# A change to a kernel

A Trainium2 kernel in raw Bass for eight cores. Each change is traced through the code before it is run; then its result is given, and at the end why.

## The inputs

From the reference program:

~~~python
kernel_name = 'mk_vit_tower_d1_tok_img4096_r4_a9e5e8'
~~~

The reference program's inputs, by name, type and shape, before any split over the cores:

~~~text
x: float32 [32, 64, 64, 2]
L0_tok_A_abslog: float32 [64, 64]
L0_tok_A_phase: float32 [64, 64]
L0_attn_Wq: float32 [1024, 4096]
L0_attn_Wk: float32 [1024, 1024]
L0_attn_Wv: float32 [1024, 1024]
L0_attn_Wo: float32 [4096, 1024]
L0_ffn_gate_w: float32 [8, 1024]
L0_ffn_base_w: float32 [1024, 1024]
L0_ffn_base_b: float32 [1024]
L0_ffn_lora_A: float32 [8, 16, 1024]
L0_ffn_lora_B: float32 [8, 1024, 16]
~~~

## The kernel

This version passes the check below. Parts that the changes do not touch are left out, as marked.

~~~python
from contextlib import ExitStack
import numpy as np
import concourse.bass as bass
from concourse import mybir
F32 = mybir.dt.float32
F16 = mybir.dt.float16
BF16 = mybir.dt.bfloat16
ALU = mybir.AluOpType
ACT = mybir.ActivationFunctionType
X = mybir.AxisListType.X
CORES = 8
P = 128
BATCH, POS, NST = 32, 64, 64
SEQS = BATCH // CORES
HID = 1024
HALF = HID // 2
TOK = SEQS * POS
TILES = TOK // P
KC = HID // P
HEADS, KVH, DH = 32, 8, 128
GRP = HEADS // KVH
H2 = GRP // 2
QW, KVW = GRP * DH, 2 * DH
GW = QW + KVW
STEPS = KVH * TILES
NE, RANK = 8, 16
ER = NE * RANK
AGW = ER + NE
PARTS = (F16, BF16)
# ... lines 30 to 32 left out
BIG = 1e30
COARSE = 16
FINE = HID // COARSE
HH = P // NST
HJ = POS // HH
CHUNK = 8
CHUNKS = HJ // CHUNK
MC = COARSE + 1
MAGIC = 12582912.0
PI = float(np.pi)
# ... lines 43 to 56 stand in the diff
WO_RING = 6
WO_LAG = 4
WO_EARLY = 3
def wo_slot(m):
    return m % WO_EARLY if m < 3 * WO_EARLY else m % (2 * WO_EARLY)
# ... lines 62 to 64 left out
WO_TAIL = {(0, "kvB"): [(0, 0), (0, 1)], (0, "t"): [(1, 0)], (0, "pt"): [(1, 1)], (0, "s"): [(2, 0), (2, 1)],
           (1, "v"): [(3, 0)], (1, "pt"): [(3, 1)]}
# ... lines 67 to 69 left out
def constants():
    p = np.arange(P)
    pos = p % POS
    inv = (1.0 / (np.float32(10000.0) ** (2.0 * np.arange(DH // 2, dtype=np.float32) / np.float32(DH)))).astype(np.float32)
    fr = pos[:, None].astype(np.float32) * inv[None, :]
    causal = pos[:, None] >= np.arange(POS)[None, :]
    s, t = p[:, None], p[None, :]
    mid = POS // 2 - 1
    cum = ((s % POS <= t % POS) * 1.0 - (s % POS <= mid) * 1.0) * (s // POS == t // POS) / 16.0
    mult = [FINE * a for a in range(COARSE)] + [1] + list(range(FINE))
    return {
        "ident": np.eye(P, dtype=np.float32),
        "rope": (np.sqrt(SCORE) * np.concatenate([np.cos(fr), np.sin(fr), -np.sin(fr)], axis=1)).astype(np.float32),
        "masks": np.concatenate([np.where(causal, 0.0, -BIG), (pos[:, None] <= np.arange(POS)[None, :]) * 1.0], axis=1).astype(np.float32),
        "cum": cum.astype(np.float32),
        "mult": np.broadcast_to(np.array(mult, np.float32), (P, len(mult))).copy(),
        "before": np.broadcast_to((np.arange(NE)[None, :] < np.arange(NE)[:, None]).astype(np.float32).reshape(1, NE * NE), (P, NE * NE)).copy(),
# ... lines 87 to 89 left out
class Region:
    def __init__(self, tensor, words):
        self.tensor, self.words, self.used = tensor, words, 0
    def take(self, *shape, dt=F32):
        n = int(np.prod(shape))
        w = n if dt == F32 else n // 2
        assert self.used + w <= self.words, (self.used, w, self.words)
        flat = self.tensor[:, self.used:self.used + w]
        self.used += w
        if dt != F32:
            flat = flat.bitcast(dt)
        names = "abcde"[:len(shape)]
        return flat.rearrange(f"p ({' '.join(names)}) -> p {' '.join(names)}", **dict(zip(names, shape)))
def positive(eng, sem, value):
    if value > 0:
        eng.wait_ge(sem, value)
def tokens_stage(nc, io, m):
    sem = m.sem
    params_in, mult_in, c_in = sem("params_in"), sem("mult_in"), sem("c_in")
    dec_arg, coarse_turns, fine_turns, mags, dec_done, coarse_trig, fine_trig = (sem("t_" + n) for n in
        ("dec_arg", "coarse_turns", "fine_turns", "mags", "dec_done", "coarse_trig", "fine_trig"))
    link, coeffs, coarse_done, fine_re, fine_im, g_pool, g_re, g_im = (sem("t_" + n) for n in
        ("link", "coeffs", "coarse_done", "fine_re", "fine_im", "g_pool", "g_re", "g_im"))
    h_done = sem("h_done")
    m.h_copied = [sem(f"h_copied{hh}") for hh in range(HH)]
    A = Region(m.work, m.work_words)
    params, cs = A.take(2, HJ), A.take(2, HJ, SEQS)
    mult = A.take(MC + FINE)
    u, small = A.take(HJ), A.take(11, HJ)
    t1, c1, d1, s1 = (A.take(HJ, MC) for _ in range(4))
    pre, pim = (A.take(HJ, COARSE) for _ in range(2))
    t2, c2, d2, s2 = (A.take(HJ, FINE) for _ in range(4))
    prod, cf = A.take(2, HJ, SEQS), A.take(2, HJ, SEQS)
    B = Region(m.base, m.base_words)
    gre, gim = (B.take(HJ, SEQS, COARSE) for _ in range(2))
    q1, q2, q3, q4 = (B.take(CHUNK, SEQS, COARSE) for _ in range(4))
    own = lambda hh: slice(hh * NST, (hh + 1) * NST)
    pH = [[m.bank[CHUNKS * hh + q][own(hh)].rearrange("p (j c a) -> p j c a", j=CHUNK, c=SEQS) for q in range(CHUNKS)] for hh in range(HH)]
    chunk = lambda q: slice(q * CHUNK, (q + 1) * CHUNK)
    mf = mult[:, MC:MC + FINE].unsqueeze(1).broadcast_to([P, CHUNK, FINE])
    mc = mult[:, 0:MC].unsqueeze(1).broadcast_to([P, HJ, MC])
    la, ph = params[:, 0, :], params[:, 1, :]
    by_fine = lambda x, q: x[:, chunk(q)].unsqueeze(2).broadcast_to([P, CHUNK, FINE])
    by_coarse = lambda x: x.unsqueeze(2).broadcast_to([P, HJ, MC])
# ... lines 134 to 137 left out
    def sync(sp):
        sp.dma_start(params.rearrange("p a j -> p (a j)"), io["params"]).then_inc(params_in, 16)
        sp.dma_start(cs.rearrange("p r j c -> p (r j c)"), io["x"]).then_inc(c_in, 16)
# ... lines 141 to 160 left out
    def tensor(pe):
        for q in range(CHUNKS):
# ... lines 163 to 166 left out
            for jj in range(CHUNK):
                j = q * CHUNK + jj
                for i, (w, e) in enumerate(((gre, c2), (gim, s2))):
                    for hh in range(HH):
                        last = nc.tensor.matmul(pH[hh][q][:, jj].rearrange("p c a -> p (c a)"), e[own(hh), j, :],
                                                w[own(hh), j].rearrange("p c a -> p (c a)"), start=(i == 0), stop=(i == 1),
                                                skip_group_check=True)
# ... lines 174 to 197 left out
    def copy(act, q, hh):
        act.wait_ge(h_done, q + 1)
        dst, src = copied(q, hh)
        nc.scalar.activation(dst, src, ACT.Copy).then_inc(m.h_copied[hh], 1)
    def copy_dve(dve, q, hh):
        dve.wait_ge(h_done, q + 1)
        dst, src = copied(q, hh)
        nc.vector.tensor_copy(dst, src).then_inc(m.h_copied[hh], 1)
    def vector(dve):
        v = nc.vector
        count = [0]
# ... lines 209 to 214 left out
        def reduced(t, k, angle, by, signal):
# ... lines 216 to 218 left out
            v.scalar_tensor_tensor(f(t), f(k), MAGIC, f(t), ALU.subtract, ALU.subtract).then_inc(signal, 1)
# ... lines 220 to 225 left out
        def factor(q):
# ... lines 227 to 229 left out
            v.tensor_tensor(gre[:, chunk(q)], q1, q2, ALU.subtract).then_inc(g_re, 1)
# ... lines 231 to 233 left out
            v.scalar_tensor_tensor(f(gim[:, chunk(q)]), f(q3), -1.0, f(q4), ALU.mult, ALU.subtract).then_inc(g_im, 1)
# ... lines 235 to 267 left out
        v.tensor_tensor(cf[:, 0], cf[:, 0], prod[:, 0], ALU.subtract).then_inc(link, 1)
        count[0] += 1
        v.tensor_tensor(cf[:, 1], cf[:, 1], prod[:, 1], ALU.add).then_inc(coeffs, 1)
# ... lines 271 to 281 left out
def norm_stage(nc, io, m):
    sem = m.sem
    rows_done, stats, var_ready, sd_ready, rs_ready, shift_ready, x_t, x_hi, x_lo = (sem("n_" + n) for n in
        ("rows_done", "stats", "var_ready", "sd_ready", "rs_ready", "shift_ready", "x_t", "x_hi", "x_lo"))
    xn_ready = [sem(f"n_xn_ready{t}") for t in range(TILES)]
    kept_rows = [sem(f"kept{t}") for t in range(TILES)]
# ... lines 288 to 291 left out
    xn = B.take(TILES, HID)
# ... lines 293 to 295 left out
    R = [m.bank[4 + i] for i in range(4)]
    pX = [[m.bank[2 * t + j][:].rearrange("p (c n) -> p c n", c=4) for j in range(2)] for t in range(TILES)]
    half = lambda j: slice(j * HALF, (j + 1) * HALF)
    def rows(pe):
        for hh in range(HH):
            pe.wait_ge(m.h_copied[hh], CHUNKS)
        for a in range(COARSE):
            last = nc.tensor.transpose(R[a // TURNS][:, (a % TURNS) * P:(a % TURNS + 1) * P], m.hT[:, a, :], m.ident[:])
            if a % TURNS == TURNS - 1:
                last.then_inc(rows_done, 1)
# ... lines 306 to 309 left out
    def keep(act, t, i):
        act.wait_ge(rows_done, i + 1)
        dst, src = kept(t, i)
        nc.scalar.activation(dst, src, ACT.Copy).then_inc(kept_rows[t], 1)
# ... lines 314 to 327 left out
    def normalise(dve):
# ... lines 329 to 334 left out
        for j in range(2):
            v.tensor_scalar(xn[:, 0, half(j)], m.ht[:, 0, half(j)], mv[:, 0, 0:1], rs[:, 0, :], ALU.subtract, ALU.mult).then_inc(xn_ready[0], 1)
# ... lines 337 to 340 left out
    def transposes(pe):
        for j in range(2):
            for t in range(TILES):
                pe.wait_ge(xn_ready[t], j + 1)
                for c in range(4 * j, 4 * j + 4):
                    last = nc.tensor.transpose(pX[t][j][:, c % 4, :], xn[:, t, c * P:(c + 1) * P], m.ident[:])
# ... lines 347 to 351 left out
    def high(act, j):
        for t in range(TILES):
            act.wait_ge(x_t, TILES * j + t + 1)
            nc.scalar.activation(columns(m.xh, t, j), features(t, j), ACT.Copy).then_inc(x_hi, 1)
    def low(dve, j):
        for t in range(TILES):
            dve.wait_ge(x_hi, TILES * j + t + 1)
            nc.vector.tensor_tensor(columns(m.xl, t, j), features(t, j), columns(m.xh, t, j), ALU.subtract).then_inc(x_lo, 1)
    return dict(rows=rows, keep=keep, moments=moments, variances=variances, root=root,
                normalise=normalise, normalise_act=normalise_act, transposes=transposes,
                high=high, low=low)
# ... lines 363 to 369 stand in the diff
        if piece[0] == "w":
            _, g, i = piece
            dst = [m.Wg[g % 2][x][:, 2 * i:2 * i + 2, :].rearrange("p k n -> p (k n)") for x in range(2)]
            src = io["wqkv"][g, :, 2 * i * GW:(2 * i + 2) * GW]
        elif piece[0] == "base":
            c = piece[1]
            dst, src = [m.BT[x][:, c, :] for x in range(2)], io["base"][c]
        elif piece == "ag":
            dst, src = [m.AG[x].rearrange("p k n -> p (k n)") for x in range(2)], io["ag"]
        else:
# ... lines 380 to 387 stand in the diff
        eng.dma_start(staged, src).then_inc(w_in[k % STAGE], 16)
    def high(act, k):
        staged, dst, _ = parts(k)
        act.wait_ge(w_in[k % STAGE], 16 * (k // STAGE + 1))
        if PIECES[k][0] == "w":
            positive(act, m.q_done, (PIECES[k][1] - 1) * TILES)
        nc.scalar.activation(dst[0], staged, ACT.Copy).then_inc(w_high, 1)
# ... lines 395 to 405 stand in the diff
    sem = m.sem
    wo_in = [sem(f"wo_in{i}") for i in range(2 * WO_EARLY)]
    wo_high, wo_low = sem("wo_high"), sem("wo_low")
    m.wo_used = sem("wo_used")
    N = 2 * HID
    D = Region(m.work, m.work_words)
    m.late = D.take(WO_EARLY, N)
    m.late_words = D.used
    early = Region(m.stage, STAGE * SLOT).take(WO_EARLY, N)
# ... lines 415 to 417 left out
    m.WoS = [[halves[i // per].take(N, dt=dt) for dt in PARTS] for i in range(WO_RING)]
    def low_done(eng, x):
        eng.wait_ge(wo_low, x + 1)
    def load(eng, x):
        slot, before = wo_slot(x), wo_before(x)
        if before is not None:
            low_done(eng, before)
        elif slot < WO_EARLY:
            m.weights_split(eng, len(PIECES))
        else:
            eng.wait_ge(m.o_copied, STEPS)
        turn = sum(wo_slot(y) == slot for y in range(x))
        eng.dma_start(slots[slot].rearrange("p (i n) -> p i n", i=2), io["wo"][x]).then_inc(wo_in[slot], 16)
    def high(act, x):
        slot = wo_slot(x)
        act.wait_ge(wo_in[slot], 16 * sum(wo_slot(y) == slot for y in range(x + 1)))
        if x < WO_RING:
            act.wait_ge(m.q_done, STEPS - TILES if x < per else STEPS)
        else:
            act.wait_ge(m.wo_used, x - WO_RING + 1)
        nc.scalar.activation(m.WoS[x % WO_RING][0], slots[slot], ACT.Copy).then_inc(wo_high, 1)
    def low(dve, x):
        slot, part = wo_slot(x), m.WoS[x % WO_RING]
        dve.wait_ge(wo_high, x + 1)
        nc.vector.tensor_tensor(part[1], slots[slot], part[0], ALU.subtract).then_inc(wo_low, 1)
    return dict(load=load, high=high, low=low, low_done=low_done)
def attention_stage(nc, io, m):
    sem, bank = m.sem, m.bank
    ident, rope, masks, cum, xh, xl = m.ident, m.rope, m.masks, m.cum, m.xh, m.xl
    W = Region(m.work, m.work_words)
    KV = W.take(2, TILES, KVW)
    K, V = KV[:, :, :, 0:DH], KV[:, :, :, DH:KVW]
    kx, gate, Ek, eGn = (W.take(TILES, DH) for _ in range(4))
    eG, KR, KD = (W.take(2, TILES, DH) for _ in range(3))
    kt1, kt2 = (W.take(TILES, 2, DH // 2) for _ in range(2))
    qnb, qsum, qrs = (W.take(2, GRP) for _ in range(3))
    knb, ksum, krs = (W.take(TILES) for _ in range(3))
# ... lines 455 to 469 stand in the diff
    kv_done, kv_copied, q_done = sem("kv_done"), sem("kv_copied"), sem("q_done")
    qmax_ready, q_read, qexp_done, q_roped, qrs_ready, q_decayed = (sem(n) for n in
        ("qmax_ready", "q_read", "qexp_done", "q_roped", "qrs_ready", "q_decayed"))
    kmax_ready, kexp_done, k_terms, k_roped, krs_ready, k_decayed = (sem(n) for n in
# ... lines 474 to 487 stand in the diff
            for name, lag in (odd if n % 2 else even):
                if lag is None:
                    if n // TILES < KVH:
                        fns[name](n // TILES)
                elif 0 <= n - lag < STEPS:
                    fns[name](n - lag, (n - lag) % 2)
                beside(n, name)
    def constants_low(pool):
        pool.wait_ge(m.ident_in, 16)
        nc.gpsimd.tensor_copy(m.identb[:], ident[:]).then_inc(mask_ready, 1)
        pool.wait_ge(m.consts_in, 48)
        nc.gpsimd.tensor_copy(m.maskb[:], masks[:, 0, :]).then_inc(mask_ready, 1)
    def tensor(pe, beside):
        mm = nc.tensor.matmul
        def project(out, g, t, cols, chunks):
            tok = slice(t * P, (t + 1) * P)
            for c in chunks:
                wv = [m.Wg[g % 2][i][:, c, cols] for i in range(2)]
                mm(out, xh[:, c, tok], wv[0], start=(c == 0), stop=False, skip_group_check=True)
# ... lines 507 to 527 stand in the diff
            pe.wait_ge(q_decayed, n + 1)
            pe.wait_ge(k_roped, g + 1)
# ... lines 530 to 536 stand in the diff
            for h in range(GRP):
                nc.tensor.transpose(TQ[:, h, :], QR[:, p, h, :], ident[:])
            for h in range(GRP):
                last = nc.tensor.transpose(TE[:, h, :], QD[:, p, h, :], ident[:])
            last.then_inc(t_done, 1)
        def q(n, p, chunks):
            return project(QP[p][:], n // TILES, n % TILES, slice(0, QW), chunks)
        def q_first(n, p):
            if n >= 2:
                pe.wait_ge(q_read, n - 1)
                pe.wait_ge(qexp_done, n - 1)
            q(n, p, range(KC // 2))
        def q_fifth(n, p):
            q(n, p, [KC // 2])
        def q_sixth(n, p):
            q(n, p, [KC // 2 + 1])
        def q_last(n, p):
            q(n, p, range(KC - 2, KC)).then_inc(q_done, 1)
        def cumulate(g):
            pe.wait_ge(gate_ready, g + 1)
            positive(pe, eG_done, g)
            positive(pe, kt_copied, TILES * g)
            mm(G.rearrange("p t d -> p (t d)"), cum[:], gate[:].rearrange("p t d -> p (t d)"), start=True, stop=True,
               skip_group_check=True).then_inc(G_done, 1)
        def scores(n, p):
            if n == 0:
                pe.wait_ge(mask_ready, 2)
# ... lines 564 to 576 stand in the diff
            last.then_inc(sc_done, 1)
# ... lines 578 to 584 stand in the diff
            positive(pe, o_copied, n)
            for b in range(2):
# ... lines 587 to 595 stand in the diff
        def q_exp(n, p):
            act.wait_ge(q_done, n + 1)
            act.wait_ge(qmax_ready, n + 1)
            positive(act, q_decayed, n - 1)
            for h in range(GRP):
                last = a(E[:, p, h, :], QP[p][:, h * DH:(h + 1) * DH], ACT.Exp, bias=qnb[:, p, h:h + 1],
                         accum_out=qsum[:, p, h:h + 1])
            last.then_inc(qexp_done, 1)
        def s_exp(n, p):
            act.wait_ge(smax_ready, n + 1)
            positive(act, p_ready, n - 1)
            for j in range(4):
                last = a(Es[:, p, j, :], SC[:, j, :], ACT.Exp, bias=snb[:, p, j:j + 1], accum_out=ssum[:, p, j:j + 1])
            last.then_inc(sexp_done, 1)
        def kv_copy(g):
            act.wait_ge(kv_done, TILES * (g + 1))
# ... lines 612 to 615 left out
            a(KV[:, g % 2], KVP, ACT.Copy).then_inc(kv_copied, 1)
        def gates(g):
            act.wait_ge(kv_copied, g + 1)
            positive(act, gate_ready, g)
# ... lines 620 to 624 left out
        def k_exp(g):
            act.wait_ge(kmax_ready, g + 1)
            positive(act, k_decayed, g)
            for t in range(TILES):
                last = a(Ek[:, t, :], K[:, g % 2, t, :], ACT.Exp, bias=knb[:, t:t + 1], accum_out=ksum[:, t:t + 1])
            last.then_inc(kexp_done, 1)
# ... lines 631 to 640 stand in the diff
            positive(act, q_decayed, TILES * (g - 1))
            positive(act, k_decayed, g)
            a(eG[:, g % 2], G, ACT.Exp)
            a(eGn, G, ACT.Exp, scale=-1.0).then_inc(eG_done, 1)
        def o_copy(n, p):
            act.wait_ge(o_done, 2 * (n + 1))
            g, t = n // TILES, n % TILES
            for b in range(2):
# ... lines 649 to 656 stand in the diff
        def rope_tab(table, dims):
            for _ in range(len(dims) - len(table.shape)):
                table = table.unsqueeze(1)
            return table.broadcast_to(dims)
        cos, sines = rope[:, 0, :], rope[:, 1:3, :]
        def q_max(n, p):
            dve.wait_ge(q_done, n + 1)
            positive(dve, qexp_done, n - 1)
            v.tensor_reduce(qnb[:, p, :], QP[p][:].rearrange("p (h d) -> p h d", h=GRP), X, ALU.max, negate=True).then_inc(qmax_ready, 1)
        def q_rope(n, p):
            q4 = QP[p][:].rearrange("p (h x d) -> p h x d", h=GRP, x=2)
            dims = [P, GRP, 2, DH // 2]
            dve.wait_ge(qexp_done, n + 1)
            positive(dve, q_roped, n)
            v.tensor_tensor(t1[:], q4, rope_tab(cos, dims), ALU.mult)
            v.tensor_tensor(t2[:, :, ::-1, :], q4, rope_tab(sines, dims), ALU.mult).then_inc(q_read, 1)
            dve.wait_ge(q_read, n + 1)
            positive(dve, t_done, n - 1)
            v.tensor_tensor(QR[:, p].rearrange("p h d -> p (h d)"), t1[:].rearrange("p h x d -> p (h x d)"),
                            t2[:].rearrange("p h x d -> p (h x d)"), ALU.add).then_inc(q_roped, 1)
        def q_decay(n, p):
            g, t = n // TILES, n % TILES
            dve.wait_ge(qexp_done, n + 1)
            dve.wait_ge(eG_done, g + 1)
            v.reciprocal(qrs[:, p, :], qsum[:, p, :]).then_inc(qrs_ready, 1)
            dve.wait_ge(qrs_ready, n + 1)
            positive(dve, t_done, n - 1)
# ... lines 684 to 693 stand in the diff
            dve.wait_ge(sexp_done, n + 1)
            v.reciprocal(srs[:, p, :], ssum[:, p, :]).then_inc(srs_ready, 1)
            dve.wait_ge(srs_ready, n + 1)
            positive(dve, pt_done, n - 1)
            v.tensor_tensor(PR[:, p], Es[:, p], srs[:, p, :].unsqueeze(2).broadcast_to([P, 4, POS]), ALU.mult).then_inc(p_ready, 1)
        def k_rope(g):
# ... lines 700 to 702 left out
            dve.wait_ge(kv_copied, g + 1)
            positive(dve, kexp_done, g)
            v.tensor_reduce(knb, Kg, X, ALU.max, negate=True).then_inc(kmax_ready, 1)
            positive(dve, k_roped, g)
            v.tensor_tensor(kt1[:], k4, rope_tab(cos, dims), ALU.mult)
            v.tensor_tensor(kt2[:, :, ::-1, :], k4, rope_tab(sines, dims), ALU.mult).then_inc(k_terms, 1)
            dve.wait_ge(k_terms, g + 1)
            positive(dve, t_done, TILES * (g - 1))
            v.tensor_tensor(KR[:, g % 2].rearrange("p t d -> p (t d)"), kt1[:].rearrange("p t x d -> p (t x d)"),
                            kt2[:].rearrange("p t x d -> p (t x d)"), ALU.add).then_inc(k_roped, 1)
# ... lines 713 to 725 stand in the diff
            v.reciprocal(krs, ksum).then_inc(krs_ready, 1)
            dve.wait_ge(krs_ready, g + 1)
            positive(dve, t_done, TILES * (g - 1))
# ... lines 729 to 743 stand in the diff
    D = Region(m.work, m.work_words)
    D.used = m.late_words
    xn, lw = D.take(TILES, HID), D.take(TILES, NE, RANK)
    x2h, x2l = D.take(TILES, KC, P, dt=F16), D.take(TILES, KC, P, dt=F16)
    lwh, lwl = D.take(TILES, P, dt=F16), D.take(TILES, P, dt=F16)
    st, mv, sd, rs = D.take(TILES, 2, 6), D.take(TILES, 2), D.take(TILES, 1), D.take(TILES, 1)
    carry = D.take(1)
    lg, ew, sel, rank, wf = (D.take(TILES, NE) for _ in range(5))
    gt, eq = D.take(TILES, NE, NE), D.take(TILES, NE, NE)
    top, ntop, wsum, wr = (D.take(TILES, 1) for _ in range(4))
    Y = [[bank[0], bank[1]], [bank[3], bank[2]]]
    XT = [bank[i][:].rearrange("p (c n) -> p c n", c=4) for i in (5, 6)]
    F = [[bank[7], bank[4]], [bank[3], bank[2]]]
    LG, LWT = bank[0], bank[1]
    y_done = [sem(f"y_done{t}") for t in range(TILES)]
    h2_ready, stats, var_ready, sd_ready, rs_ready, xn_ready, hb_ready = (sem("o_" + n) for n in
        ("h2_ready", "stats", "var_ready", "sd_ready", "rs_ready", "xn_ready", "hb_ready"))
    x_t, x_hi, x_lo, lg_done, top_ready, ew_ready, lw_ready, lw_t, lw_hi, lw_lo, f_done, fin_ready, out_done = (sem("o_" + n) for n in
        ("x_t", "x_hi", "x_lo", "lg_done", "top_ready", "ew_ready", "lw_ready", "lw_t", "lw_hi", "lw_lo", "f_done", "fin_ready", "out_done"))
    link, link2 = sem("o_link"), sem("o_link2")
    cols = lambda y: slice(y * HALF, (y + 1) * HALF)
    def project(pe, t, x, ys=(0, 1)):
        for y in ys:
            if x == 0:
                if t == 0:
                    pe.wait_ge(m.q_read, STEPS - 1 + y)
# ... lines 770 to 776 stand in the diff
            for i in range(2):
                head = 2 * x + i
                for part in range(2):
                    w = m.WoS[x % WO_RING][part][:, i * HID + y * HALF:i * HID + (y + 1) * HALF]
                    last = nc.tensor.matmul(Y[t][y][:], m.oT[:, t, head, :], w, start=(head == 0 and part == 0),
# ... lines 782 to 786 left out
    def x_transpose(pe, t):
        pe.wait_ge(xn_ready, t + 1)
        if t == 0:
            pe.wait_ge(m.pt_copied, STEPS)
            pe.wait_ge(m.kt_copied, STEPS)
        positive(pe, x_lo, t)
        for c in range(KC):
            last = nc.tensor.transpose(XT[c // 4][:, c % 4, :], xn[:, t, c * P:(c + 1) * P], m.ident[:])
        last.then_inc(x_t, 1)
    def gates(pe, t):
# ... lines 797 to 803 stand in the diff
            last = nc.tensor.matmul(LG[:, 0:AGW], x2l[:, t, c, :], m.AG[0][:, c, :], start=False, stop=(c == KC - 1))
        last.then_inc(lg_done, 1)
    def base(pe, t, y):
        mm = nc.tensor.matmul
        if t == 0:
            pe.wait_ge(m.o_copied, STEPS)
            m.weights_split(pe, len(PIECES))
        for c in range(KC):
            mm(F[t][y][:], x2h[:, t, c, :], m.BT[0][:, c, cols(y)], start=(c == 0), stop=False)
            mm(F[t][y][:], x2h[:, t, c, :], m.BT[1][:, c, cols(y)], start=False, stop=False)
            mm(F[t][y][:], x2l[:, t, c, :], m.BT[0][:, c, cols(y)], start=False, stop=False)
    def lw_transpose(pe, t):
        pe.wait_ge(lw_ready, t + 1)
        positive(pe, lw_lo, t)
        nc.tensor.transpose(LWT[:, 0:P], lw[:, t].rearrange("p e r -> p (e r)"), m.ident[:]).then_inc(lw_t, 1)
    def lora(pe, t):
        pe.wait_ge(lw_lo, t + 1)
        for y in range(2):
            for i, (w, x) in enumerate(((lwh, 0), (lwh, 1), (lwl, 0))):
# ... lines 823 to 827 left out
    def high(act, t):
        act.wait_ge(x_t, t + 1)
        for j in range(2):
            nc.scalar.activation(x2h[:, t, 4 * j:4 * j + 4, :], XT[j], ACT.Copy).then_inc(x_hi, 1)
# ... lines 832 to 834 left out
    def lw_high(act, t):
        act.wait_ge(lw_t, t + 1)
        nc.scalar.activation(lwh[:, t, :], LWT[:, 0:P], ACT.Copy).then_inc(lw_hi, 1)
    v = nc.vector
    def residual(dve, t):
        dve.wait_ge(y_done[t], 1)
        for y in range(2):
            hs = m.ht[:, t, cols(y)]
            v.tensor_tensor(hs, Y[t][y][:], hs, ALU.add).then_inc(h2_ready if y else stats, 1)
# ... lines 844 to 850 left out
    def normalise(dve, t):
# ... lines 852 to 855 left out
        v.tensor_scalar(xn[:, t, :], m.ht[:, t, :], mv[:, t, 0:1], rs[:, t, :], ALU.subtract, ALU.mult).then_inc(xn_ready, 1)
    def add_bias(pool, t):
        pool.wait_ge(xn_ready, t + 1)
        nc.gpsimd.tensor_tensor(m.ht[:, t, :], m.ht[:, t, :], m.bias[:], ALU.add).then_inc(hb_ready, 1)
    def low(dve, t):
        for j in range(2):
            dve.wait_ge(x_hi, 2 * t + j + 1)
            last = v.tensor_tensor(x2l[:, t, 4 * j:4 * j + 4, :], XT[j], x2h[:, t, 4 * j:4 * j + 4, :], ALU.subtract)
        last.then_inc(x_lo, 1)
    def gating(dve, t):
        dve.wait_ge(lg_done, t + 1)
        count = [6 * t]
        def step(ins):
            count[0] += 1
            ins.then_inc(link, 1)
            dve.wait_ge(link, count[0])
# ... lines 872 to 874 left out
        me, other = l.unsqueeze(2).broadcast_to([P, NE, NE]), l.unsqueeze(1).broadcast_to([P, NE, NE])
# ... lines 876 to 879 left out
        step(v.tensor_tensor(gt[:, t], gt[:, t], eq[:, t], ALU.add))
        step(v.tensor_reduce(rank[:, t, :], gt[:, t], X, ALU.add))
        step(v.tensor_scalar(sel[:, t, :], rank[:, t, :], 1.5, None, ALU.is_lt))
    def weights(dve, t):
        dve.wait_ge(ew_ready, t + 1)
        count = [4 * t]
        def step(ins):
            count[0] += 1
            ins.then_inc(link2, 1)
            dve.wait_ge(link2, count[0])
        step(v.tensor_tensor(ew[:, t, :], ew[:, t, :], sel[:, t, :], ALU.mult))
        step(v.tensor_reduce(wsum[:, t, :], ew[:, t, :], X, ALU.add))
        step(v.reciprocal(wr[:, t, :], wsum[:, t, :]))
        step(v.tensor_scalar(wf[:, t, :], ew[:, t, :], wr[:, t, :], LORA_SCALE, ALU.mult, ALU.mult))
        v.tensor_tensor(lw[:, t], LG[:, 0:ER].rearrange("p (e r) -> p e r", e=NE), wf[:, t, :].unsqueeze(2).broadcast_to([P, NE, RANK]),
                        ALU.mult).then_inc(lw_ready, 1)
    def lw_low(dve, t):
        dve.wait_ge(lw_hi, t + 1)
        v.tensor_tensor(lwl[:, t, :], LWT[:, 0:P], lwh[:, t, :], ALU.subtract).then_inc(lw_lo, 1)
    def finish(dve, t):
        dve.wait_ge(hb_ready, t + 1)
        for y in range(2):
            dve.wait_ge(f_done, 2 * t + y + 1)
            hs = m.ht[:, t, cols(y)]
            v.tensor_tensor(hs, F[t][y][:], hs, ALU.add).then_inc(fin_ready, 1)
    def store(eng, t):
        for y in range(2):
            eng.wait_ge(fin_ready, 2 * t + y + 1)
            eng.dma_start(io["out"][t * P:(t + 1) * P, cols(y)], m.ht[:, t, cols(y)]).then_inc(out_done, 16)
    def stored(eng):
        eng.wait_ge(out_done, 16 * 2 * TILES)
    return dict(project=project, x_transpose=x_transpose, gates=gates, base=base, lw_transpose=lw_transpose, lora=lora,
                           root=root, high=high, weigh=weigh, lw_high=lw_high, residual=residual, normalise=normalise,
                           add_bias=add_bias, low=low, gating=gating, weights=weights, lw_low=lw_low, finish=finish,
                           store=store, stored=stored)
def build(nc, io):
    with ExitStack() as ctx:
        m = Names()
        m.sb = lambda name, shape, dt=F32: ctx.enter_context(nc.sbuf_tensor(name, shape, dt))
        m.sem = lambda name: ctx.enter_context(nc.semaphore(name))
        m.work_words, m.base_words = 12800, KC * HID
        m.work, m.base = m.sb("work", [P, m.work_words]), m.sb("base_parts", [P, m.base_words])
        m.stage = m.sb("stage", [P, STAGE * SLOT])
        m.Wg_words = [m.sb(f"group{i}", [P, KC * GW]) for i in range(2)]
        m.oT_words = m.sb("oT", [P, TILES * HEADS * P // 2])
        m.Wg = [[r.take(KC, GW, dt=dt) for dt in PARTS] for r in (Region(w, KC * GW) for w in m.Wg_words)]
        base = Region(m.base, m.base_words)
        m.BT = [base.take(KC, HID, dt=dt) for dt in PARTS]
        m.hT = Region(m.oT_words, COARSE * SEQS * HJ).take(COARSE, SEQS * HJ)
        m.oT = m.oT_words[:].bitcast(BF16).rearrange("p (t h n) -> p t h n", t=TILES, h=HEADS)
        m.ht = m.sb("h_rows", [P, TILES, HID])
        m.xh, m.xl = m.sb("x_high", [P, KC, TOK], F16), m.sb("x_low", [P, KC, TOK], F16)
        m.AG = [m.sb(f"ag_part{i}", [P, KC, AGW], dt)[:] for i, dt in enumerate(PARTS)]
        m.LB = [m.sb(f"lb_part{i}", [P, HID], dt)[:] for i, dt in enumerate(PARTS)]
        m.ident, m.rope, m.masks = m.sb("ident", [P, P]), m.sb("rope", [P, 3, DH // 2]), m.sb("masks", [P, 2, POS])
        m.identb, m.maskb = m.sb("ident_bf16", [P, P], BF16), m.sb("mask_bf16", [P, POS], BF16)
        m.cum, m.before, m.bias = m.sb("cum", [P, P]), m.sb("before", [P, NE, NE]), m.sb("bias", [P, HID])
        m.eps, m.halfpi = m.sb("eps", [P, 1]), m.sb("halfpi", [P, 1])
        m.bank = [ctx.enter_context(nc.psum_tensor(f"bank{i}", [P, HALF], F32)) for i in range(8)]
        m.consts_in, m.ident_in, late_in, small = m.sem("consts_in"), m.sem("ident_in"), m.sem("late_in"), m.sem("small")
        tok = tokens_stage(nc, io, m)
        norm = norm_stage(nc, io, m)
        m.q_done = None
        wts = weights_stage(nc, io, m)
# ... lines 944 to 959 stand in the diff
            tok["sync"](sp)
            sp.dma_start(m.ident[:], io["ident"]).then_inc(m.ident_in, 16)
            for k in range(PAIRS):
                wts["load"](sp, k)
            sp.dma_start(m.rope[:].rearrange("p a b -> p (a b)"), io["rope"]).then_inc(m.consts_in, 16)
            sp.dma_start(m.masks[:].rearrange("p a b -> p (a b)"), io["masks"]).then_inc(m.consts_in, 16)
            sp.dma_start(m.cum[:], io["cum"]).then_inc(m.consts_in, 16)
            sp.dma_start(m.before[:].rearrange("p a b -> p (a b)"), io["before"]).then_inc(late_in, 16)
            sp.dma_start(m.bias[:], io["base_b"].rearrange("(a n) -> a n", a=1).broadcast_to([P, HID])).then_inc(late_in, 16)
            for k in range(PAIRS, len(PIECES)):
                wts["load"](sp, k)
            for x in range(WO_N):
                wo["load"](sp, x)
            for t in range(TILES):
                out["store"](sp, t)
            out["stored"](sp)
        @block.gpsimd
        def _(pool):
            tok["decays"](pool)
            tok["powers"](pool)
            for q in range(CHUNKS):
                tok["factors"](pool, q)
# ... lines 982 to 987 stand in the diff
        @block.tensor
        def _(pe):
            tok["tensor"](pe)
            pe.wait_ge(m.ident_in, 16)
            norm["rows"](pe)
            norm["transposes"](pe)
            def between(n, name):
                for x, y in WO_TAIL.get((n - STEPS, name), []):
# ... lines 996 to 1013 left out
        def _(act):
# ... lines 1015 to 1023 left out
            for k in range(PAIRS):
                wts["high"](act, k)
# ... lines 1026 to 1032 left out
            act.preload_act_table_set("natural_log_exp_and_others")
            norm["high"](act, 0)
            norm["high"](act, 1)
            def between(n, name):
                for k in highs.get((n, name), []):
# ... lines 1038 to 1043 stand in the diff
            act.preload_act_table_set("sqrt_and_others")
            out["root"](act, 0)
            out["high"](act, 0)
            out["root"](act, 1)
            out["weigh"](act, 0)
            out["high"](act, 1)
# ... lines 1050 to 1053 left out
        def _(dve):
# ... lines 1055 to 1063 left out
            norm["normalise"](dve)
            for j in range(2):
                norm["low"](dve, j)
            def between(n, name):
                for k in lows.get((n, name), []):
# ... lines 1069 to 1074 stand in the diff
            dve.wait_ge(late_in, 32)
            out["residual"](dve, 0)
            out["normalise"](dve, 0)
            out["low"](dve, 0)
# ... lines 1079 to 1082 left out
            out["low"](dve, 1)
# ... lines 1084 to 1089 left out
def kernel(x, L0_tok_A_abslog, L0_tok_A_phase, L0_attn_Wq, L0_attn_Wk, L0_attn_Wv, L0_attn_Wo, L0_ffn_gate_w, L0_ffn_base_w,
# ... lines 1091 to 1094 left out
    rows = lambda w, n: w.reshape(-1, P, n)
    heads = lambda w: np.asarray(w).reshape(HID, KVH, -1)
    wqkv = np.concatenate([heads(L0_attn_Wq), heads(L0_attn_Wk), heads(L0_attn_Wv)], axis=2)
    wqkv = wqkv.reshape(KC, P, KVH, GW).transpose(2, 1, 0, 3).reshape(KVH, P, KC * GW)
    ag = np.concatenate([np.asarray(L0_ffn_lora_A).reshape(ER, HID), np.asarray(L0_ffn_gate_w)], axis=0).T
    poles = np.stack([np.asarray(L0_tok_A_abslog), np.asarray(L0_tok_A_phase)])
    shared = {
        "wqkv": wqkv,
        "wo": np.asarray(L0_attn_Wo).reshape(WO_N, 2, P, HID).transpose(0, 2, 1, 3),
        "base": rows(np.asarray(L0_ffn_base_w).T, HID),
        "base_b": np.asarray(L0_ffn_base_b),
        "ag": ag.reshape(KC, P, AGW).transpose(1, 0, 2).reshape(P, KC * AGW),
# ... lines 1107 to 1113 left out
    io = {k: nc.dram_tensor(f"in_{k}", a.shape, mybir.dt.from_np(a.dtype), kind="ExternalInput").ap() for k, a in maps[0].items()}
    io["out"] = nc.dram_tensor("out_rows", (TOK, HID), F32, kind="ExternalOutput").ap()
    build(nc, io)
    maps = [{f"in_{k}": a for k, a in one.items()} for one in maps]
    done = run_bass_kernel_spmd(nc, maps, core_ids=list(range(CORES)))
    rows = np.concatenate([done.results[i]["out_rows"].reshape(1, HH, SEQS, HJ, HID) for i in range(CORES)], axis=0)
    return rows.transpose(0, 2, 1, 3, 4).reshape(BATCH, POS, HID)
~~~

## The check

Each version is built for the chip and then run in the instruction-level simulator with its race detector on. The run must end, and the outputs must be finite and agree with the reference within bounds. A version can fail by a data race, a semaphore race, a deadlock, NaN or inf, wrong values, a read of memory that it has not written, or a refusal by the build. The simulator fills memory that was never written with NaN and refuses most reads of bytes that still belong to an earlier tile.

## Change 1, to the kernel above

~~~diff
--- before.py
+++ after.py
@@ -43,14 +43,13 @@
 PAIRS = KC // 2
 AUX = ["ag"] + [("base", c) for c in range(KC)] + ["lb"]
 AUX_PER_GROUP = 2
-PIECES, GROUP_END, AUX_END = [], [], {}
+PIECES = []
 for g in range(KVH):
-    PIECES += [("w", g, i) for i in range(PAIRS)]
-    GROUP_END.append(len(PIECES))
-    if g:
-        for a in AUX[(g - 1) * AUX_PER_GROUP:g * AUX_PER_GROUP]:
-            PIECES.append(a)
-            AUX_END[a] = len(PIECES)
+    own = [("w", g, i) for i in range(PAIRS)]
+    aux = AUX[(g - 1) * AUX_PER_GROUP:g * AUX_PER_GROUP] if g else []
+    PIECES += own[:2] + aux + own[2:]
+SPLIT_BY = {a: k + 1 for k, a in enumerate(PIECES)}
+POOLED = [a[0] != "w" or a[1] == 0 for a in PIECES]
 STAGE = 4
 SLOT = 2 * GW
 WO_N = HEADS // 2
@@ -363,7 +362,7 @@
 def weights_stage(nc, io, m):
     sem = m.sem
     w_in = [sem(f"w_in{i}") for i in range(STAGE)]
-    w_high, w_first, w_ready = sem("w_high"), sem("w_first"), sem("w_ready")
+    w_high, w_pool, w_vec = sem("w_high"), sem("w_pool"), sem("w_vec")
     ring = Region(m.stage, STAGE * SLOT).take(STAGE, SLOT)
     def parts(k):
         piece = PIECES[k]
@@ -380,8 +379,8 @@
             dst, src = m.LB, io["lb"]
         return ring[:, k % STAGE, 0:src.shape[-1]], dst, src
     def split(eng, count):
-        positive(eng, w_first, min(count, PAIRS))
-        positive(eng, w_ready, count - PAIRS)
+        positive(eng, w_pool, sum(POOLED[:max(count, 0)]))
+        positive(eng, w_vec, count - sum(POOLED[:max(count, 0)]))
     def load(eng, k):
         staged, _, src = parts(k)
         split(eng, k - STAGE + 1)
@@ -395,11 +394,11 @@
     def low_pool(pool, k):
         staged, dst, _ = parts(k)
         pool.wait_ge(w_high, k + 1)
-        nc.gpsimd.tensor_tensor(dst[1], staged, dst[0], ALU.subtract).then_inc(w_first, 1)
+        nc.gpsimd.tensor_tensor(dst[1], staged, dst[0], ALU.subtract).then_inc(w_pool, 1)
     def low(dve, k):
         staged, dst, _ = parts(k)
         dve.wait_ge(w_high, k + 1)
-        nc.vector.tensor_tensor(dst[1], staged, dst[0], ALU.subtract).then_inc(w_ready, 1)
+        nc.vector.tensor_tensor(dst[1], staged, dst[0], ALU.subtract).then_inc(w_vec, 1)
     m.weights_split = split
     return dict(load=load, high=high, low=low, low_pool=low_pool)
 def wo_weights_stage(nc, io, m):
@@ -455,15 +454,15 @@
     snb, ssum, srs = (W.take(2, 4) for _ in range(3))
     E, QR, QD = (W.take(2, GRP, DH) for _ in range(3))
     t1, t2 = (W.take(GRP, 2, DH // 2) for _ in range(2))
-    QT, ET = W.take(2, 2, GRP, POS, dt=F16), W.take(2, GRP, POS)
-    KRT, KDT = W.take(2, P, dt=F16), W.take(P)
-    Lm, Es, PR = (W.take(2, 4, POS) for _ in range(3))
+    QT, ET = W.take(2, GRP, POS), W.take(2, GRP, POS)
+    KRT, KDT = W.take(P), W.take(P)
+    Es, PR = (W.take(2, 4, POS) for _ in range(2))
     PT = W.take(2, H2 * P)
     QP, KVP = bank[0:2], bank[2][:].rearrange("p (t d) -> p t d", t=TILES)
     TQ, TE = (bank[i][:].rearrange("p (h d) -> p h d", h=GRP) for i in (3, 4))
     KG = bank[5][:].rearrange("p (i d) -> p i d", i=4)
     G, KRP, KDP = KG[:, 0:TILES, :], KG[:, TILES, :], KG[:, TILES + 1, :]
-    SC, PTP = bank[6][:, 0:4 * POS].rearrange("p (j t) -> p j t", j=4), bank[6][:, 0:H2 * P]
+    SC = bank[6][:, 0:4 * POS].rearrange("p (j t) -> p j t", j=4)
     LT = bank[6][:, 4 * POS:].rearrange("p (h t) -> p h t", h=GRP)
     OP = [bank[i][:, 0:GRP * POS].rearrange("p (h t) -> p h t", h=GRP) for i in (7, 4)]
     own = lambda b: slice(b * POS, (b + 1) * POS)
@@ -474,14 +473,13 @@
         ("kmax_ready", "kexp_done", "k_terms", "k_roped", "krs_ready", "k_decayed"))
     kabs_done, knegexp_done, kln_done, gate_ready, G_done, eG_done = (sem(n) for n in
         ("kabs_done", "knegexp_done", "kln_done", "gate_ready", "G_done", "eG_done"))
-    t_done, kt_done, qt_copied, kt_high, kt_copied, qt_low = (sem(n) for n in
-        ("t_done", "kt_done", "qt_copied", "kt_high", "kt_copied", "qt_low"))
+    t_done, kt_done, qt_copied, kt_copied = (sem(n) for n in ("t_done", "kt_done", "qt_copied", "kt_copied"))
     sc_done, smax_ready, sexp_done, srs_ready, p_ready = (sem(n) for n in
         ("sc_done", "smax_ready", "sexp_done", "srs_ready", "p_ready"))
     pt_done, pt_copied, o_done, o_copied = (sem(n) for n in ("pt_done", "pt_copied", "o_done", "o_copied"))
     mask_ready = sem("mask_ready")
-    m.kv_copied, m.q_done, m.o_copied, m.q_read, m.qexp_done, m.qt_copied, m.qt_low = (
-        kv_copied, q_done, o_copied, q_read, qexp_done, qt_copied, qt_low)
+    m.kv_copied, m.q_done, m.o_copied, m.q_read, m.qexp_done, m.qt_copied = (
+        kv_copied, q_done, o_copied, q_read, qexp_done, qt_copied)
     m.kt_copied, m.pt_copied = kt_copied, pt_copied
     def run(even, odd, fns, beside):
         for n in range(STEPS + 3):
@@ -507,21 +505,25 @@
                 mm(out, xh[:, c, tok], wv[1], start=False, stop=False, skip_group_check=True)
                 last = mm(out, xl[:, c, tok], wv[0], start=False, stop=(c == KC - 1), skip_group_check=True)
             return last
-        def kv(g, t):
+        def kv(g, t, pieces=range(PAIRS)):
             positive(pe, kv_copied, g)
-            for i in range(PAIRS):
-                m.weights_split(pe, GROUP_END[g] - PAIRS + i + 1)
+            for i in pieces:
+                m.weights_split(pe, SPLIT_BY[("w", g, i)])
                 if g == 0 and t == 0:
                     pe.wait_ge(m.x_split, TILES * (i // 2 + 1))
                 last = project(KVP[:, t, :], g, t, slice(QW, GW), range(2 * i, 2 * i + 2))
-            last.then_inc(kv_done, 1)
+            if PAIRS - 1 in pieces:
+                last.then_inc(kv_done, 1)
         def kv_second(g):
             if g == 0:
                 kv(0, 0)
             kv(g, 1)
         def kv_first(g):
             if g + 1 < KVH:
-                kv(g + 1, 0)
+                kv(g + 1, 0, range(PAIRS // 2))
+        def kv_first_rest(g):
+            if g + 1 < KVH:
+                kv(g + 1, 0, range(PAIRS // 2, PAIRS))
         def transposes(n, p):
             g, t = n // TILES, n % TILES
             pe.wait_ge(q_roped, n + 1)
@@ -530,7 +532,6 @@
             pe.wait_ge(k_decayed, g + 1)
             positive(pe, qt_copied, 2 * n)
             positive(pe, kt_copied, n)
-            positive(pe, qt_low, n)
             positive(pe, o_copied, n - 1)
             nc.tensor.transpose(KRP, KR[:, g % 2, t, :], ident[:])
             nc.tensor.transpose(KDP, KD[:, g % 2, t, :], ident[:]).then_inc(kt_done, 1)
@@ -564,13 +565,11 @@
             positive(pe, pt_copied, n)
             mm(SC, m.identb[:], m.maskb[:].unsqueeze(1).broadcast_to([P, 4, POS]), start=True, stop=False, skip_group_check=True)
             pe.wait_ge(qt_copied, 2 * (n + 1))
-            pe.wait_ge(qt_low, n + 1)
             pe.wait_ge(kt_copied, n + 1)
             for hp in range(H2):
                 for b in range(2):
-                    rows = lambda x: QT[:, x, b, 2 * hp:2 * hp + 2, :].rearrange("p h t -> p (h t)")
-                    for i, (x, y) in enumerate(((0, 0), (0, 1), (1, 0))):
-                        mm(SC[:, 2 * hp + b, :], rows(x), KRT[:, y, own(b)], start=False, stop=(i == 2), skip_group_check=True)
+                    mm(SC[:, 2 * hp + b, :], QT[:, b, 2 * hp:2 * hp + 2, :].rearrange("p h t -> p (h t)"), KRT[:, own(b)],
+                       start=False, stop=True, skip_group_check=True)
             for b in range(2):
                 last = mm(LT[own(b)].rearrange("p h t -> p (h t)"), KDT[:, own(b)], ET[:, b].rearrange("p h t -> p (h t)"),
                           start=True, stop=True, skip_group_check=True)
@@ -578,7 +577,8 @@
         def p_transpose(n, p):
             pe.wait_ge(p_ready, n + 1)
             for hp in range(H2):
-                last = nc.tensor.transpose(PTP[:, hp * P:(hp + 1) * P], PR[:, p, 2 * hp:2 * hp + 2, :].rearrange("p b t -> p (b t)"), ident[:])
+                last = mm(LT[:, 2 * hp:2 * hp + 2, :].rearrange("p h t -> p (h t)"), PR[:, p, 2 * hp:2 * hp + 2, :].rearrange("p b t -> p (b t)"),
+                          ident[:], start=False, stop=True, is_transpose=True, skip_group_check=True)
             last.then_inc(pt_done, 1)
         def values(n, p):
             pe.wait_ge(pt_copied, n + 1)
@@ -587,9 +587,9 @@
                 mm(OP[b].rearrange("p h t -> p (h t)"), V[own(b), (n // TILES) % 2, n % TILES, :], PT[own(b), p, :],
                    start=True, stop=True, skip_group_check=True).then_inc(o_done, 1)
         pe.wait_ge(m.consts_in, 48)
-        run([("kvB", None), ("qa", 0), ("t", 1), ("q5", 0), ("pt", 2), ("q6", 0), ("qc", 0), ("s", 1), ("G", None), ("v", 2)],
-            [("qa", 0), ("q5", 0), ("q6", 0), ("qc", 0), ("t", 1), ("pt", 2), ("kvA", None), ("s", 1), ("v", 2)],
-            {"kvA": kv_first, "kvB": kv_second, "qa": q_first, "G": cumulate, "q5": q_fifth, "q6": q_sixth, "qc": q_last, "t": transposes,
+        run([("kvB", None), ("qa", 0), ("q5", 0), ("t", 1), ("q6", 0), ("pt", 2), ("qc", 0), ("s", 1), ("G", None), ("v", 2)],
+            [("qa", 0), ("q5", 0), ("q6", 0), ("qc", 0), ("kvA", None), ("t", 1), ("pt", 2), ("kvR", None), ("s", 1), ("v", 2)],
+            {"kvA": kv_first, "kvR": kv_first_rest, "kvB": kv_second, "qa": q_first, "G": cumulate, "q5": q_fifth, "q6": q_sixth, "qc": q_last, "t": transposes,
              "s": scores, "pt": p_transpose, "v": values}, beside)
     def scalar(act, beside):
         a = nc.scalar.activation
@@ -631,10 +631,10 @@
         def t_copy(n, p):
             act.wait_ge(kt_done, n + 1)
             positive(act, sc_done, n)
-            a(KRT[:, 0, :], KRP, ACT.Copy)
-            a(KDT, KDP, ACT.Copy).then_inc(kt_high, 1)
+            a(KRT, KRP, ACT.Copy)
+            a(KDT, KDP, ACT.Copy).then_inc(kt_copied, 1)
             act.wait_ge(t_done, n + 1)
-            for src, dst in ((TQ, QT[:, 0]), (TE, ET[:])):
+            for src, dst in ((TQ, QT), (TE, ET)):
                 a(dst.rearrange("p b h t -> p h b t"), src[:].rearrange("p h (b t) -> p h b t", b=2), ACT.Copy).then_inc(qt_copied, 1)
         def decays(g):
             act.wait_ge(G_done, g + 1)
@@ -649,8 +649,8 @@
                 dst = m.oT[:, :, g * GRP:(g + 1) * GRP, (2 * t + b) * HJ:(2 * t + b + 1) * HJ]
                 last = a(dst, OP[b].rearrange("p h (x j) -> p x h j", x=HH), ACT.Copy, scale=0.5)
             last.then_inc(o_copied, 1)
-        run([("qe", 1), ("se", 2), ("o", 3), ("kvc", None), ("kg", None), ("tc", 1), ("ke", None), ("d", None)],
-            [("qe", 1), ("se", 2), ("o", 3), ("tc", 1)],
+        run([("kvc", None), ("kg", None), ("tc", 1), ("ke", None), ("qe", 0), ("d", None), ("o", 2), ("se", 1)],
+            [("qe", 0), ("tc", 1), ("o", 2), ("se", 1)],
             {"kvc": kv_copy, "kg": gates, "ke": k_exp, "d": decays, "qe": q_exp, "tc": t_copy, "se": s_exp, "o": o_copy}, beside)
     def vector(dve, beside):
         v = nc.vector
@@ -684,10 +684,8 @@
             for h in range(GRP):
                 last = v.scalar_tensor_tensor(QD[:, p, h, :], E[:, p, h, :], qrs[:, p, h:h + 1], eG[:, g % 2, t, :], ALU.mult, ALU.mult)
             last.then_inc(q_decayed, 1)
-        def s_soft(n, p):
+        def s_max(n, p):
             dve.wait_ge(sc_done, n + 1)
-            positive(dve, pt_copied, n - 1)
-            v.scalar_tensor_tensor(Lm[:, p], LT, BIG, masks[:, 1, :].unsqueeze(1).broadcast_to([P, GRP, POS]), ALU.min, ALU.mult)
             positive(dve, sexp_done, n - 1)
             v.tensor_reduce(snb[:, p, :], SC, X, ALU.max, negate=True).then_inc(smax_ready, 1)
         def s_prob(n, p):
@@ -713,13 +711,6 @@
             dve.wait_ge(kln_done, g + 1)
             positive(dve, G_done, g)
             v.scalar_tensor_tensor(gate, Kg, 0.0, kx, ALU.min, ALU.subtract).then_inc(gate_ready, 1)
-        def k_tlow(n, p):
-            dve.wait_ge(kt_high, n + 1)
-            v.tensor_tensor(KRT[:, 1, :], KRP, KRT[:, 0, :], ALU.subtract).then_inc(kt_copied, 1)
-        def q_tlow(n, p):
-            dve.wait_ge(qt_copied, 2 * n + 1)
-            v.tensor_tensor(QT[:, 1].rearrange("p b h t -> p h b t"), TQ[:].rearrange("p h (b t) -> p h b t", b=2),
-                            QT[:, 0].rearrange("p b h t -> p h b t"), ALU.subtract).then_inc(qt_low, 1)
         def k_decay(g):
             dve.wait_ge(kexp_done, g + 1)
             dve.wait_ge(eG_done, g + 1)
@@ -729,15 +720,15 @@
             for t in range(TILES):
                 last = v.scalar_tensor_tensor(KD[:, g % 2, t, :], Ek[:, t, :], krs[:, t:t + 1], eGn[:, t, :], ALU.mult, ALU.mult)
             last.then_inc(k_decayed, 1)
-        def pt_add(n, p):
+        def pt_mask(n, p):
             dve.wait_ge(pt_done, n + 1)
             positive(dve, o_done, 2 * (n - 1))
-            v.tensor_tensor(PT[:, p, :], PTP, Lm[:, p].rearrange("p h t -> p (h t)"), ALU.add).then_inc(pt_copied, 1)
+            v.scalar_tensor_tensor(PT[:, p, :].rearrange("p (h t) -> p h t", h=GRP), LT, BIG,
+                                   masks[:, 1, :].unsqueeze(1).broadcast_to([P, GRP, POS]), ALU.min, ALU.mult).then_inc(pt_copied, 1)
         dve.wait_ge(m.consts_in, 48)
-        run([("qm", 1), ("ss", 2), ("qr", 1), ("qd", 1), ("sp", 2), ("kr", None), ("ktl", 1), ("qtl", 1), ("pta", 2)],
-            [("qm", 1), ("ss", 2), ("qr", 1), ("kd", None), ("qd", 1), ("sp", 2), ("ktl", 1), ("qtl", 1), ("pta", 2)],
-            {"kr": k_rope, "kd": k_decay, "qm": q_max, "qr": q_rope, "qd": q_decay, "ktl": k_tlow, "qtl": q_tlow, "ss": s_soft,
-             "sp": s_prob, "pta": pt_add}, beside)
+        run([("kr", None), ("ptm", 2), ("qm", 0), ("sm", 1), ("qr", 0), ("kd", None), ("qd", 0), ("sp", 1)],
+            [("qm", 0), ("qr", 0), ("ptm", 2), ("qd", 0), ("sm", 1), ("sp", 1)],
+            {"kr": k_rope, "kd": k_decay, "qm": q_max, "qr": q_rope, "qd": q_decay, "sm": s_max, "sp": s_prob, "ptm": pt_mask}, beside)
     return dict(tensor=tensor, scalar=scalar, vector=vector, constants_low=constants_low)
 def output_stage(nc, io, m, wo):
     sem, bank = m.sem, m.bank
@@ -770,7 +761,6 @@
                     pe.wait_ge(m.qexp_done, STEPS - 1 + y)
                 else:
                     pe.wait_ge(m.qt_copied, 2 * STEPS)
-                    pe.wait_ge(m.qt_low, STEPS)
                     pe.wait_ge(m.kv_copied, KVH)
             pe.wait_ge(m.o_copied, ((2 * x + 1) // GRP + 1) * TILES)
             wo["low_done"](pe, x)
@@ -797,7 +787,7 @@
         pe.wait_ge(x_lo, t + 1)
         pe.wait_ge(h2_ready, t + 1)
         positive(pe, lw_ready, t)
-        m.weights_split(pe, AUX_END["ag"])
+        m.weights_split(pe, SPLIT_BY["ag"])
         for c in range(KC):
             nc.tensor.matmul(LG[:, 0:AGW], x2h[:, t, c, :], m.AG[0][:, c, :], start=(c == 0), stop=False)
             nc.tensor.matmul(LG[:, 0:AGW], x2h[:, t, c, :], m.AG[1][:, c, :], start=False, stop=False)
@@ -944,16 +934,16 @@
         att = attention_stage(nc, io, m)
         wo = wo_weights_stage(nc, io, m)
         out = output_stage(nc, io, m, wo)
-        highs, lows = {}, {}
+        highs, lows, aside = {}, {}, []
         for g in range(1, KVH):
-            n, w = (g - 1) * TILES, GROUP_END[g] - PAIRS
-            end = GROUP_END[g + 1] - PAIRS if g + 1 < KVH else len(PIECES)
-            aux = list(range(w + PAIRS, end))
-            highs.update({(n, "qe"): [w], (n, "tc"): [w + 1], (n, "d"): [w + 2], (n + 1, "qe"): [w + 3], (n + 1, "tc"): aux})
-            lows.update({(n, "sp"): [w], (n, "pta"): [w + 1], (n + 1, "ss"): [w + 2], (n + 1, "sp"): [w + 3],
-                         (n + 1, "pta"): aux[:1], (n + 2, "ss"): aux[1:]})
-        wo_highs = {(STEPS - 2, "d"): [0], (STEPS - 1, "qe"): [1], (STEPS - 1, "tc"): [2], (STEPS, "qe"): [3], (STEPS, "o"): [4], (STEPS, "tc"): [5]}
-        wo_lows = {(STEPS - 1, "ss"): [0], (STEPS - 1, "pta"): [1], (STEPS, "ss"): [2], (STEPS, "pta"): [3], (STEPS + 1, "pta"): [4, 5]}
+            n = (g - 1) * TILES
+            w = [SPLIT_BY[("w", g, i)] - 1 for i in range(PAIRS)]
+            aux = list(range(w[1] + 1, w[2]))
+            highs.update({(n - 1, "tc"): w[:1], (n - 1, "se"): w[1:2], (n, "kg"): aux, (n, "se"): w[2:]})
+            lows.update({(n - 1, "sm"): w[:1], (n, "kr"): w[1:2], (n, "sp"): w[2:3], (n + 1, "qm"): w[3:]})
+            aside += [(n, k) for k in aux]
+        wo_highs = {(STEPS - 1, "qe"): [0], (STEPS - 1, "tc"): [1], (STEPS - 1, "se"): [2], (STEPS, "tc"): [3], (STEPS, "se"): [4, 5]}
+        wo_lows = {(STEPS - 1, "sm"): [0], (STEPS - 1, "sp"): [1], (STEPS, "ptm"): [2], (STEPS, "sp"): [3], (STEPS + 1, "ptm"): [4, 5]}
         block = ctx.enter_context(nc.Block())
         @block.sync
         def _(sp):
@@ -982,6 +972,9 @@
             for k in range(PAIRS):
                 wts["low_pool"](pool, k)
             att["constants_low"](pool)
+            for n, k in aside:
+                pool.wait_ge(m.q_done, n + 1)
+                wts["low_pool"](pool, k)
             pool.wait_ge(late_in, 32)
             for t in range(TILES):
                 out["add_bias"](pool, t)
@@ -1038,6 +1031,8 @@
                     wts["high"](act, k)
                 for x in wo_highs.get((n, name), []):
                     wo["high"](act, x)
+            for i in range(2):
+                wts["high"](act, SPLIT_BY[("w", 1, i)] - 1)
             att["scalar"](act, between)
             for x in range(WO_RING, WO_N):
                 wo["high"](act, x)
@@ -1069,6 +1064,8 @@
                     wts["low"](dve, k)
                 for x in wo_lows.get((n, name), []):
                     wo["low"](dve, x)
+            for i in range(2):
+                wts["low"](dve, SPLIT_BY[("w", 1, i)] - 1)
             att["vector"](dve, between)
             for x in range(WO_RING, WO_N):
                 wo["low"](dve, x)
~~~

### Trace

**Step 1. Hunks in order.**
- Constants: `PIECES` now places aux pieces between w1 and w2 of a group. `SPLIT_BY` and `POOLED` replace `GROUP_END` and `AUX_END`.
- Weights stage: `w_pool` and `w_vec` replace `w_first` and `w_ready`. `split` waits on both. `low_pool` increments `w_pool`, `low` increments `w_vec`.
- Attention allocations: `QT`, `KRT` become F32 with no low part. `Lm` and `PTP` go.
- Semaphores `kt_high`, `qt_low` go.
- PE: `kv` takes a piece range and `kv_first_rest` is new. `transposes` and `scores` lose the `qt_low` waits. `scores` does one matmul per block. `p_transpose` writes into `LT` (bank 6) with `start=False`. The run lists change.
- ACT: `t_copy` writes `KRT`, `KDT` and increments `kt_copied`. Lags shrink by one.
- DVE: `s_max` replaces `s_soft`, `pt_mask` replaces `pt_add`, and the two low-part functions go. The run lists change.
- Output stage: a `qt_low` wait goes, and `SPLIT_BY["ag"]` is used.
- `build`: new `highs`, `lows`, `aside` and wo tables. Pool handles aux lows. ACT and DVE each get a loop for w(1,0) and w(1,1) before attention.

**Step 2. Piece indices.** Group 0 is 0..3. Group 1: w0=4, w1=5, aux 6 and 7, w2=8, w3=9. Group 2: 10, 11, aux 12 and 13, 14, 15. `AUX` has ten entries, so groups 6 and 7 have none. `POOLED` is true for 0..3 and all aux; `"ag"[0]` is `"a"` and `"lb"[0]` is `"l"`, so the strings classify properly. Ring slots are `k % 4`.

**Step 3. New attention memory.** `QT` was 2·2·4·64 fp16 = 512 words and is 2·4·64 fp32 = 512. `KRT` stays at 128 words. `Lm` gave back 512. Space shrinks.

**Step 4. `LT` accumulation.** Does the transpose find the right bits? `scores` writes `SC` from the mask with `start=True`, adds `QT·KRT`, then writes `LT[own(b)]` with `start=True`, which clears the bits of bank 6 on that half's quadrants and sets them on the `LT` columns. `SC` is not accumulated afterwards, so losing its bits does no harm. `p_transpose` with `start=False` then meets set bits in `LT` columns. The Trainium skill, on PSUM, says a 1- or 2-byte transpose never accumulates; these are fp32, and it reports that an fp32 transpose set the bits, but does not say plainly that one adds. This stays a small doubt. Bank order: `p_transpose` waits `p_ready`, behind `sexp_done`, behind ACT's read of `SC`; `pt_mask` waits `pt_done`; the next `scores` waits `pt_copied`. That chain closes the bank 6 accesses.

**Step 5. ACT's order of highs.** `low` waits `w_high >= k+1`, so highs must run in index order. Before attention: 0..3, then 4, 5. Table for g=1, n=0: `(n - 1, "tc")` and `(n - 1, "se")` have n=-1 and never fire, so 4 and 5 are not repeated. Then (0,"kg"): 6, 7; (0,"se"): 8, 9; (1,"tc"): 10; (1,"se"): 11; (2,"kg"): 12, 13. This is ascending, each exactly once.

**Step 6. DVE's order of lows.** The preloop `for i in range(2): wts["low"](dve, SPLIT_BY[("w", 1, i)] - 1)` does 4 and 5. The table for g=1 is `{(n - 1, "sm"): w[:1], (n, "kr"): w[1:2], (n, "sp"): w[2:3], (n + 1, "qm"): w[3:]}` with n=0 and w=[4,5,8,9]. The key (-1,"sm") never fires. Does (0,"kr") fire? The even list begins `("kr", None)`, `run` starts at n=0, and `beside(n, name)` is unconditional. `between` looks up `lows.get((0, "kr"))` = [5] and runs `wts["low"](dve, 5)` again. So piece 5 gets its low twice: once before attention and once after `k_rope(0)`. Unlike ACT, DVE uses `(n, ...)` for the second piece, and the preloop overlaps it.

**Step 7. What the second `low(5)` touches.** It reads `ring[:, 1]` and `Wg[1][0]` chunks 2..3, writes `Wg[1][1]` chunks 2..3, and increments `w_vec`. Its only wait is `w_high >= 6`, long met.
Who else writes slot 1? `load(9)`: 9 % 4 = 1, and it waits `split(eng, 6)`, which is `w_pool >= 4` and `w_vec >= 6 - 4 = 2`. The first lows of 4 and 5 give `w_vec` = 2. So SP may issue the DMA of piece 9 into slot 1 as soon as the first `low(5)` is done. The second `low(5)` stands behind `k_rope(0)`, whose `kv_copied >= 1` needs PE and ACT work. Nothing makes the DMA wait for it, and nothing makes it wait for the DMA: `high(9)` waits `w_in[1]` on ACT, but the DVE waits before (0,"kr") concern kv and k values, and ACT issues high 9 only at (0,"se"), later in its queue. A DMA write and a DVE read of slot 1 are therefore unordered.

**Step 8. The shifted count.** The duplicate also makes `w_vec` 3 before `low(8)`. `load(12)` waits `split(9)`: pooled in 0..8 is 6, so `w_vec >= 3`. It can pass with `low(8)` still reading slot 0 (8 % 4 = 0): a second race of the same kind. PE's `kv(1, 0, ...)` waits `SPLIT_BY[("w", 1, 2)]` = 9, the same count, so it can read `Wg[1][1]` before `low(8)` writes it. PE's read of piece 5's low part, released by `w_vec >= 2`, is also not ordered after the second write. If the DMA lands first, the low part becomes piece 9 minus the high of piece 5, wrong numbers as well.

**Step 9. Could something stop earlier?** Deadlock: `load(8)` needs pool 4, vec 1; `load(10)` needs pool 5, which `low_pool(6)` gives after `q_done >= 1`. On PE, `qc`(0) precedes `G`, ACT's `d` follows `qe`(0), and DVE's `kd`(0) follows `qm`, `qr`; at n=1, `kvR` needs lows 8 and 9, at (0,"sp") and (1,"qm"), with highs at (0,"se"). No cycle appears. `w_vec` is incremented only by DVE in queue order and `w_pool` only by Pool, so no semaphore mixes sources. Operands: GpSimd's aux lows read and write SBUF only. `pt_mask` has one PSUM tensor input (`LT`) with SBUF masks.

**Step 10. Weighing.** The double `low(5)` is fixed by the tables. Its slot 1 read against the DMA of piece 9 is unordered by any printed wait, and it comes at the start of attention, before outputs could be compared. The early `w_vec` waits add further races. Wrong values would follow later. Forecast: the race detector stops it on the staging ring or `Wg`.

Verdict before the run: it fails with a data race (chance of passing: 4 in 100).

### Result

The version failed with a data race.

~~~text
RaceCondition: Single-core race (core 0)
READ(stage) without proper synchronization with prior op WRITE(stage) that updates w_in1 to 48, but this READ only waited on w_in1 >= 32. The prior op is SDMA packets on HWDGE queue of SP (qSPDynamicHW) engines 0,1,2,3,4,5,6,7,8,9,10,11,12,13,14,15 (#17 on engine 0).
Prior Instruction I-77 :  SP DMACopy wait:S[w_vec]>=2 out=[dt.float32@stage_set+1536:[[6144, 128], [1, 1536]]] in=[dt.float32@in_wqkv_set+791040:[[6144, 128], [1, 1536]]] queue=qSPDynamicHW mode=Copy oob_is_err=True cce_op=AluOpType.bypass single_packet=False ant_dge_precooked=True  update:S[w_in1]+=16
Current Instruction I-3535 : DVE TensorTensor wait:S[w_high]>=6 out=[dt.bfloat16@group1_set+7680:[[12288, 128], [1, 1536]]] in=[dt.float32@stage_set+1536:[[6144, 128], [1, 1536]], dt.float16@group1_set+1536:[[12288, 128], [1, 1536]]] op=AluOpType.subtract  update:S[w_vec]++1
~~~

## Trying a fix

Steps 6 and 7 found this. I-3535, waiting `w_high` >= 6, is the second `low(5)`. I-77, waiting `w_vec` >= 2, is the load of piece 9 into the same slot, taking `w_in1` to 48. The repair must run `low(5)` once; the table has it, so the preloop needs only piece 4.

~~~diff
--- before.py
+++ after.py
@@ -1065,6 +1065,5 @@
                 for x in wo_lows.get((n, name), []):
                     wo["low"](dve, x)
-            for i in range(2):
-                wts["low"](dve, SPLIT_BY[("w", 1, i)] - 1)
+            wts["low"](dve, SPLIT_BY[("w", 1, 0)] - 1)
             att["vector"](dve, between)
             for x in range(WO_RING, WO_N):
~~~

`w_vec` reaches 2 only at (0, "kr"), so the load of piece 9 follows the last read of its slot, and later counts match their pieces again. No cycle appears: `k_rope(0)` needs `kv_copied`, which ACT gives before it waits for piece 9 at (0, "se"), and PE wants piece 5 only at n = 1. What remains is whether the fp32 transpose adds onto `LT` and whether the left-out waits suit the new order. Chance of passing: 85 in 100.

The patched version passed the check.

The run confirms that one `low` for piece 5 ends the race; the patched version was not run on a chip. The patch cures the fault and gives up part of the hoist: piece 5's `low`, and with it the load of piece 9, waits behind `k_rope(0)`, while its `high` stays early. Dropping the table's `(n, "kr")` entry for g=1 instead would keep both pieces before attention.

## Why change 1 failed

The deciding rule is the code's: a staging slot is reloaded once its piece's `low` is counted, so each `low` must run exactly once. In the earlier kernel pieces 4 and 5 had one table entry each and no loop before attention. A chip could be harmed: nothing makes the load of piece 9 wait for the late read, which never awaited that load's full semaphore count either, so the read may find bytes of piece 9 in the slot. Such a wait would not mend it, since the slot would then hold piece 9.

The trace in hindsight. Steps 6 and 7 decided it and hold: the key `(0, "kr")` fires while `(-1, "sm")` does not, and `load(9)` is released at `w_vec` 2. One remark in step 1 is false: of ACT's lags only those of `qe`, `se` and `o` shrink by one, while `tc` stays at 1; nothing later rests on it.

Step 8's skewed count follows from the same duplicate; the message does not name it, and the patched version lacks it. Step 4's doubt about an fp32 transpose adding with `start=False` stays for a chip: the patched version keeps that line, and the pass settles it for the simulator only. Step 9's search for a cycle also passes over left-out lines, such as those of `gates`; the patched version's run ended without a deadlock.

To carry over. When work is moved out of a table-driven loop into a prologue, list every table key for the first trip and check that each moved item still runs exactly once, since negative keys drop out by themselves and a key at trip 0 does not. A duplicate that increments a counted semaphore also releases later waits early.
